# A change to a kernel

A Trainium2 kernel in raw Bass. Each change is traced through the code before it is run; then its result is given, and at the end why.

## The inputs

From the reference program:

~~~python
kernel_name = 'mk_prb_d1_jaxref_r4_a5c8c1'
~~~

The reference program's inputs, by name, type and shape:

~~~text
L0_attn_x: float32 [8, 1024, 256]
L0_attn_Wq: float32 [256, 1024]
L0_attn_bq: float32 [1024]
L0_attn_Wkv: float32 [256, 256]
L0_attn_bkv: float32 [256]
L0_attn_Wo: float32 [1024, 256]
L0_ffn_W_r: float32 [256, 256]
L0_ffn_W_k: float32 [256, 256]
L0_ffn_W_v: float32 [256, 256]
L0_ffn_mu_r: float32 [256]
L0_ffn_mu_k: float32 [256]
~~~

## The kernel

This version passes the check below.

~~~python
import concourse.bass as bass
from concourse import mybir
from contextlib import ExitStack
B, T, E = 8, 1024, 256
H, D = 8, 128
P = 128
CT = E // P
CHUNK = 256
TPC = CHUNK // P
NC = T // CHUNK
NT = T // P
PAIRS = H // 2
STEPS = NT * H
SCALE = float(D) ** -0.5
EPS = 1e-5
MASKED = 1e30
HUGE = 3e38
T_LAG = 3
PV_LAG = 6
XBUF = 4
LEAD = 7
LAST_IT = STEPS + LEAD
PER = TPC * H
def fillers():
    at = {it: [] for it in range(LAST_IT)}
    for c in range(NC):
        turns = {1: ("FK", c, 0), 3: ("Q", c, 3), 7: ("XT", c + 1, 0), 8: ("FV", c, 0), 9: ("KV", c + 1, 0),
                 11: ("Q", c + 1, 0), 12: ("Q", c + 1, 1), 13: ("WO", c, 0), 14: ("Q", c + 1, 2),
                 15: ("KT", c + 1, 0)}
        for i, u in sorted(turns.items()):
            at[c * PER + i].append(u)
        at[c * PER + PER + 5].append(("WO", c, 1))
    for c in range(NC):
        at[c * PER + 6].append(("FR", c, 0))
    return at
FILL = fillers()
START = [("XT", 0, 0), ("KV", 0, 0), ("KT", 0, 0)] + [("Q", 0, p) for p in range(PAIRS - 1)]
SHARED = NT // 2 * H
G_BANK = {u: k % 3 for k, u in enumerate(START)}
for k, u in enumerate([u for it in range(SHARED) for u in FILL[it]]):
    G_BANK[u] = (k + 1) % 3
G_ORDER = [(0, u) for it in range(LEAD, STEPS) for u in FILL[it]]
for lead in range(LEAD):
    G_ORDER += [(0, u) for u in FILL[STEPS + lead]] + [(1, u) for u in FILL[lead]]
G_FIRST = [(None, u) for u in START] + [(0, u) for lead in range(LEAD) for u in FILL[lead]]
def used_before(order, k):
    bank = G_BANK.get(order[k][1], 0)
    for back in range(1, len(order)):
        if G_BANK.get(order[k - back][1], 0) == bank:
            return k - back, order[k - back]
    return None
def t_banks(s):
    n = s // H + 1
    return [(k, min(4, n - k)) for k in range(0, n, 4)]
T_FIRST = [sum(len(t_banks(r)) for r in range(s)) for s in range(STEPS + 1)]
T_BODY = T_FIRST[STEPS]
def build(nc, x_d, wq_d, wkv_d, wo_d, wr_d, wk_d, wv_d, bq_d, bkv_d, mu_d, pet_d, petok_d, out_d):
    F, R = mybir.dt.float32, mybir.dt.float32r
    ALU, ACT = mybir.AluOpType, mybir.ActivationFunctionType
    x_v = x_d.rearrange("b (c t p) e -> (b c) p t e", t=TPC, p=P)
    out_v = out_d.rearrange("b (n p) e -> (b n) p e", p=P)
    with ExitStack() as ctx:
        def sb(name, shape, dt=F):
            return ctx.enter_context(nc.sbuf_tensor(name, shape, dt))
        def pb(name, shape):
            return ctx.enter_context(nc.psum_tensor(name, shape, F))
        def sem(name):
            return ctx.enter_context(nc.semaphore(name))
        wq = [sb(f"wq{i}", [P, CT, H * D], R) for i in range(2)]
        wkv = [sb(f"wkv{i}", [P, CT, 2 * D], R) for i in range(2)]
        wo = [sb(f"wo{i}", [P, H, E], R) for i in range(2)]
        wr = [sb(f"wr{i}", [P, CT, E], R) for i in range(2)]
        wk = [sb(f"wk{i}", [P, CT, E], R) for i in range(2)]
        wv = [sb(f"wv{i}", [P, CT, E], R) for i in range(2)]
        bq = sb("bq", [P, H])
        mu = sb("mu", [P, 4])
        omu = sb("omu", [P, 4])
        bkv = sb("bkv", [P, 2 * D])
        kpos = sb("kpos", [P, NT, D])
        pet = sb("pet", [P, T])
        mask = sb("mask", [P, T])
        ident = sb("ident", [P, P])
        kt = [sb(f"kt{i}", [P, T], R) for i in range(2)]
        v = [sb(f"v{i}", [P, NT, D], R) for i in range(2)]
        xtok = sb("xtok", [P, NC, TPC, E])
        xn = sb("xn", [P, TPC, E])
        stats = sb("stats", [P, TPC, 6])
        mv = sb("mv", [P, TPC, 2])
        rstd = sb("rstd", [P, TPC])
        vare = sb("vare", [P, TPC])
        half = sb("half", [P, TPC])
        xnt = sb("xnt", [P, 2, CT, CHUNK + 1])
        xt = [sb(f"xt{i}", [P, 2, CT, CHUNK], R) for i in range(2)]
        qt = [sb(f"qt{i}", [P, 2, H, CHUNK], R) for i in range(2)]
        qtmp = sb("qtmp", [P, 2, CHUNK])
        mix = sb("mix", [P, CT, CHUNK])
        mh = [sb(f"mh{i}", [P, CT, CHUNK], R) for i in range(2)]
        ka = sb("ka", [P, CT, CHUNK])
        kh = [sb(f"kh{i}", [P, CT, CHUNK], R) for i in range(2)]
        gate = sb("gate", [P, TPC, E])
        gated = sb("gated", [P, TPC, E])
        X = sb("X", [P, XBUF, T])
        bias = sb("bias", [P, XBUF])
        total = sb("total", [P, XBUF])
        rec = sb("rec", [P, XBUF])
        pt = [sb(f"pt{i}", [P, 2, NT, 2 * P], R) for i in range(2)]
        ot = [sb(f"ot{i}", [P, H, P], R) for i in range(2)]
        pS = [pb(f"pS{i}", [P, 2, 512]) for i in range(2)]
        pT = [pb(f"pT{i}", [P, 512]) for i in range(2)]
        pO = pb("pO", [P, 512])
        pG = pb("pG", [P, 512])
        x_loaded = [sem(f"x_loaded{c}") for c in range(NC)]
        small_loaded = sem("small_loaded")
        wa_loaded = sem("wa_loaded")
        wo_loaded = sem("wo_loaded")
        wa_hi = sem("wa_hi")
        wa_lo = sem("wa_lo")
        wo_hi = sem("wo_hi")
        wo_lo = sem("wo_lo")
        consts = sem("consts")
        kpos_ready = sem("kpos_ready")
        filled = {k: sem(f"filled_{k}") for k in ("XT", "KV", "KT", "Q", "FK", "FR", "FV", "WO")}
        bn_done = sem("bn_done")
        var_ready = sem("var_ready")
        rstd_ready = sem("rstd_ready")
        xn_ready = sem("xn_ready")
        xnt_ready = sem("xnt_ready")
        xnt_kept = sem("xnt_kept")
        xnt_zero = sem("xnt_zero")
        xt_hi = sem("xt_hi")
        xt_ready = sem("xt_ready")
        kv_ready = sem("kv_ready")
        kt_hi = sem("kt_hi")
        kt_ready = sem("kt_ready")
        v_hi = sem("v_hi")
        v_ready = sem("v_ready")
        q_sum = sem("q_sum")
        q_hi = sem("q_hi")
        q_ready = sem("q_ready")
        prev_ready = sem("prev_ready")
        mix_ready = sem("mix_ready")
        mix_hi = sem("mix_hi")
        mix_split = sem("mix_split")
        relu_ready = sem("relu_ready")
        square_ready = sem("square_ready")
        ka_hi = sem("ka_hi")
        ka_split = sem("ka_split")
        tanh_ready = sem("tanh_ready")
        gate_ready = sem("gate_ready")
        gated_ready = sem("gated_ready")
        mixed = sem("mixed")
        out_ready = sem("out_ready")
        stored = [sem(f"stored{c}") for c in range(NC)]
        s_filled = sem("s_filled")
        masked = sem("masked")
        exp_done = sem("exp_done")
        rec_ready = sem("rec_ready")
        normed = sem("normed")
        t_filled = sem("t_filled")
        t_hi = sem("t_hi")
        t_lo = sem("t_lo")
        pv_done = sem("pv_done")
        o_hi = sem("o_hi")
        o_lo = sem("o_lo")
        dve_passed = sem("dve_passed")
        pool_passed = sem("pool_passed")
        stage = X[:, :, :].rearrange("p a n -> p (a n)")
        SIZES = [("wq", CT * H * D), ("wkv", CT * 2 * D), ("wr", CT * E), ("wk", CT * E), ("wv", CT * E)]
        OFF = {}
        off = 0
        for name, n in SIZES:
            OFF[name] = (off, n)
            off += n
        W = {"wq": wq, "wkv": wkv, "wr": wr, "wk": wk, "wv": wv}
        def staged(name):
            a, n = OFF[name]
            return stage[:, a:a + n].rearrange("p (t n) -> p t n", t=CT)
        wo_stage = stage[:, 0:H * E].rearrange("p (t n) -> p t n", t=H)
        def chunk_no(b, c):
            return 0 if b is None else b * NC + c
        def g_bank(*u):
            k = G_BANK.get(u, 0)
            return pS[k - 1][:, 1, :] if k else pG[:, :]
        block = ctx.enter_context(nc.Block())
        @block.sync
        def _(sp):
            sp.dma_start(xtok[:, 0, :, :], x_v[0, :, :, :]).then_inc(x_loaded[0], 16)
            for name, src in (("wkv", wkv_d), ("wq", wq_d), ("wk", wk_d), ("wr", wr_d), ("wv", wv_d)):
                sp.dma_start(staged(name), src.rearrange("(t p) n -> p t n", p=P)).then_inc(wa_loaded, 16)
            sp.wait_ge(wa_lo, len(SIZES))
            sp.dma_start(wo_stage, wo_d.rearrange("(t p) n -> p t n", p=P)).then_inc(wo_loaded, 16)
            for c in range(1, NC):
                sp.dma_start(xtok[:, c, :, :], x_v[c, :, :, :]).then_inc(x_loaded[c], 16)
            def store(b, c, t):
                sp.wait_ge(out_ready, b * NT + c * TPC + t + 1)
                sp.dma_start(out_v[bass.ds(b * NT + c * TPC + t, 1), :, :].rearrange("a p e -> (a p) e"),
                             xtok[:, c, t, :]).then_inc(stored[c], 16)
            with sp.Fori(0, B) as b:
                for c in range(NC):
                    for t in range(TPC):
                        store(b, c, t)
                    sp.wait_ge(stored[c], (b + 1) * (16 * TPC))
                    sp.dma_start(xtok[:, c, :, :],
                                 x_v[bass.ds((b * NC + NC + c) % (B * NC), 1), :, :, :]
                                 .rearrange("a p t e -> (a p) t e")).then_inc(x_loaded[c], 16)
            for c in range(NC):
                sp.wait_ge(stored[c], 16 * TPC * B)
                sp.wait_ge(x_loaded[c], 16 * (B + 1))
        @block.gpsimd
        def _(pool):
            pool.dma_start(bkv[:, :], bkv_d).then_inc(small_loaded, 16)
            pool.dma_start(kpos[:, :, :], petok_d.rearrange("(n p) d -> p n d", p=P)).then_inc(small_loaded, 16)
            pool.dma_start(bq[:, :], bq_d).then_inc(small_loaded, 16)
            pool.dma_start(mu[:, :], mu_d).then_inc(small_loaded, 16)
            pool.dma_start(pet[:, :], pet_d).then_inc(small_loaded, 16)
            nc.gpsimd.memset(ident[:, :], 0.0).then_inc(consts, 1)
            nc.gpsimd.memset(half[:, :], -0.5).then_inc(consts, 1)
            nc.gpsimd.memset(mask[:, :], 0.0).then_inc(consts, 1)
            pool.wait_ge(consts, 3)
            nc.gpsimd.affine_select(out=ident[:, :], in_=ident[:, :], compare_op=ALU.not_equal, fill=1.0,
                                    base=0, pattern=[[-1, P]], channel_multiplier=1).then_inc(consts, 1)
            tri = mask[:, T - P:T]
            nc.gpsimd.affine_select(out=tri, in_=tri, compare_op=ALU.is_ge, fill=MASKED,
                                    base=0, pattern=[[-1, P]], channel_multiplier=1).then_inc(consts, 1)
            def inv_std(n):
                pool.wait_ge(var_ready, n + 1)
                nc.gpsimd.tensor_tensor(rstd[:, :], vare[:, :], half[:, :], ALU.pow).then_inc(rstd_ready, 1)
            def split_xt(n, slot):
                pool.wait_ge(xnt_ready, n + 1)
                nc.gpsimd.tensor_tensor(xt[1][:, slot, :, :], xnt[:, slot, :, 1:CHUNK + 1],
                                        xt[0][:, slot, :, :].bitcast(F), ALU.subtract).then_inc(xt_ready, 1)
            def split_v(n, c):
                pool.wait_ge(v_hi, n + 1)
                tiles = slice(c * TPC, (c + 1) * TPC)
                nc.gpsimd.tensor_tensor(v[1][:, tiles, :], xn[:, :, D:2 * D], v[0][:, tiles, :].bitcast(F),
                                        ALU.subtract).then_inc(v_ready, 1)
            def split_q(n, slot, p):
                pool.wait_ge(q_hi, n * PAIRS + p + 1)
                hs = slice(2 * p, 2 * p + 2)
                nc.gpsimd.tensor_tensor(qt[1][:, slot, hs, :], qtmp[:, :, :], qt[0][:, slot, hs, :].bitcast(F),
                                        ALU.subtract).then_inc(q_ready, 1)
            def split_mix(n, which):
                pool.wait_ge(mix_hi, 2 * n + which + 1)
                nc.gpsimd.tensor_tensor(mh[1][:, :, :], mix[:, :, :], mh[0][:, :, :].bitcast(F),
                                        ALU.subtract).then_inc(mix_split, 1)
            def turn(b, it):
                s = it - 1
                if 0 <= s < STEPS:
                    w = (s // H + 1) * P
                    j = s % XBUF
                    pool.wait_ge(rec_ready, b * STEPS + s + 1)
                    pool.sem_inc(pool_passed, 1)
                    nc.gpsimd.tensor_scalar(X[:, j, 0:w], X[:, j, 0:w], rec[:, j:j + 1], 1.0,
                                            ALU.mult, ALU.mult).then_inc(normed, 1)
                c, i = it // PER, it % PER
                if it < STEPS:
                    if i == 0:
                        inv_std(chunk_no(b, c + 1))
                    if i == 2:
                        split_mix(chunk_no(b, c), 1)
                        pool.wait_ge(ka_hi, b * NC + c + 1)
                        nc.gpsimd.tensor_tensor(kh[1][:, :, :], ka[:, :, :], kh[0][:, :, :].bitcast(F),
                                                ALU.subtract).then_inc(ka_split, 1)
                    if i == 14:
                        split_mix(chunk_no(b, c + 1), 0)
                elif it == STEPS + 4:
                    split_v(chunk_no(b, NC), 0)
                for kind, c, p in FILL[it]:
                    if kind == "XT":
                        split_xt(chunk_no(b, c), c % 2)
                    elif kind == "KV" and c < NC:
                        split_v(chunk_no(b, c), c)
                    elif kind == "Q":
                        split_q(chunk_no(b, c), c % 2, p)
                    elif kind == "FK":
                        pool.wait_ge(relu_ready, b * NC + c + 1)
                        nc.gpsimd.tensor_tensor(ka[:, :, :], ka[:, :, :], ka[:, :, :], ALU.mult
                                                ).then_inc(square_ready, 1)
                    elif kind == "FV":
                        pool.wait_ge(gated_ready, b * NC + c + 1)
                        nc.gpsimd.tensor_tensor(xtok[:, c, :, :], xtok[:, c, :, :], gated[:, :, :],
                                                ALU.add).then_inc(mixed, 1)
            inv_std(0)
            split_xt(0, 0)
            split_v(0, 0)
            for p in range(PAIRS - 1):
                split_q(0, 0, p)
            split_mix(0, 0)
            for it in range(LEAD):
                turn(0, it)
            with pool.Fori(0, B) as b:
                for it in range(LEAD, STEPS):
                    turn(b, it)
                for it in range(LEAD):
                    turn(b, STEPS + it)
                    turn(b + 1, it)
        @block.scalar
        def _(act):
            for n, (name, _) in enumerate((("wkv", 0), ("wq", 0), ("wk", 0), ("wr", 0), ("wv", 0))):
                if n == 0:
                    act.wait_ge(wa_loaded, 16 * len(SIZES))
                nc.scalar.copy(W[name][0][:, :, :], staged(name)).then_inc(wa_hi, 1)
            def xt_out(b, c):
                n = chunk_no(b, c)
                slot = c % 2
                act.wait_ge(filled["XT"], n + 1)
                g = g_bank("XT", c, 0).rearrange("p (t n) -> p t n", t=CT)
                if c % NC:
                    nc.scalar.copy(xnt[:, slot, :, 0:1], xnt[:, 1 - slot, :, CHUNK:CHUNK + 1]
                                   ).then_inc(xnt_kept, 1)
                nc.scalar.copy(xt[0][:, slot, :, :], g).then_inc(xt_hi, 1)
                nc.scalar.copy(xnt[:, slot, :, 1:CHUNK + 1], g).then_inc(xnt_ready, 1)
            def kt_out(b, c):
                act.wait_ge(filled["KT"], chunk_no(b, c) + 1)
                k0 = (c % NC) * CHUNK
                nc.scalar.activation(kt[0][:, k0:k0 + CHUNK], g_bank("KT", c, 0)[:, 0:CHUNK], ACT.Copy, scale=-1.0
                                     ).then_inc(kt_hi, 1)
            def v_out(b, c):
                act.wait_ge(kv_ready, 2 * chunk_no(b, c) + 2)
                tiles = slice((c % NC) * TPC, (c % NC + 1) * TPC)
                nc.scalar.copy(v[0][:, tiles, :], xn[:, :, D:2 * D]).then_inc(v_hi, 1)
            def q_out(b, c, p):
                act.wait_ge(q_sum, (chunk_no(b, c) * PAIRS + p) * 2 + 2)
                nc.scalar.copy(qt[0][:, c % 2, 2 * p:2 * p + 2, :], qtmp[:, :, :]).then_inc(q_hi, 1)
            def mix_out(n, which):
                act.wait_ge(mix_ready, (2 * n + which + 1) * CT)
                nc.scalar.copy(mh[0][:, :, :], mix[:, :, :]).then_inc(mix_hi, 1)
            def turn(b, it):
                first = it - PV_LAG
                if 0 <= first < STEPS and first % 2 == 0:
                    pair = first // 2
                    act.wait_ge(pv_done, b * (STEPS // 2) + pair + 1)
                    h = first % H
                    if h == 0 and not (isinstance(b, int) and pair == 0):
                        act.wait_ge(filled["WO"], b * NT + first // H)
                    nc.scalar.copy(ot[0][:, h:h + 2, :],
                                   pO[:, 0:2 * P].rearrange("p (h q) -> p h q", h=2)).then_inc(o_hi, 1)
                s = it - T_LAG
                if 0 <= s < STEPS:
                    half_q = slice((s % 2) * P, (s % 2 + 1) * P)
                    for m, (k, nk) in enumerate(t_banks(s)):
                        u = T_FIRST[s] + m
                        act.wait_ge(t_filled, b * T_BODY + u + 1)
                        nc.scalar.copy(pt[0][:, (s // 2) % 2, k:k + nk, half_q],
                                       pT[u % 2][:, 0:nk * P].rearrange("p (k q) -> p k q", k=nk)
                                       ).then_inc(t_hi, 1)
                s = it - 1
                if 0 <= s < STEPS:
                    w = (s // H + 1) * P
                    j = s % XBUF
                    act.wait_ge(masked, b * STEPS + s + 1)
                    nc.scalar.activation(X[:, j, 0:w], X[:, j, 0:w], ACT.Exp, bias=bias[:, j:j + 1],
                                         scale=-1.0, accum_out=total[:, j:j + 1]).then_inc(exp_done, 1)
                for kind, c, p in FILL[it]:
                    if kind == "XT":
                        xt_out(b, c)
                    elif kind == "KT":
                        if c == NC:
                            act.wait_ge(s_filled, (b + 1) * STEPS)
                        kt_out(b, c)
                    elif kind == "KV" and c < NC:
                        v_out(b, c)
                    elif kind == "FK":
                        act.wait_ge(filled["FK"], b * NC + c + 1)
                        nc.scalar.activation(ka[:, :, :], g_bank(kind, c, p).rearrange("p (t n) -> p t n", t=CT),
                                             ACT.Relu).then_inc(relu_ready, 1)
                    elif kind == "FR":
                        act.wait_ge(filled["FR"], b * NC + c + 1)
                        nc.scalar.activation(gate[:, :, :], g_bank(kind, c, p).rearrange("p (t n) -> p t n", t=TPC),
                                             ACT.Tanh, scale=0.5).then_inc(tanh_ready, 1)
                    elif kind == "Q":
                        q_out(b, c, p)
                c, i = it // PER, it % PER
                if it < STEPS:
                    if i == 2:
                        mix_out(chunk_no(b, c), 1)
                        act.wait_ge(square_ready, b * NC + c + 1)
                        nc.scalar.copy(kh[0][:, :, :], ka[:, :, :]).then_inc(ka_hi, 1)
                    if i == 14:
                        act.wait_ge(filled["FR"], b * NC + c + 1)
                        mix_out(chunk_no(b, c + 1), 0)
                elif it == STEPS + 4:
                    act.wait_ge(pv_done, (b + 1) * (STEPS // 2))
                    v_out(b, NC)
            xt_out(None, 0)
            kt_out(None, 0)
            v_out(None, 0)
            for p in range(PAIRS - 1):
                q_out(None, 0, p)
            mix_out(0, 0)
            act.wait_ge(wo_loaded, 16)
            nc.scalar.copy(wo[0][:, :, :], wo_stage).then_inc(wo_hi, 1)
            for it in range(LEAD):
                turn(0, it)
            with act.Fori(0, B) as b:
                for it in range(LEAD, STEPS):
                    turn(b, it)
                for it in range(LEAD):
                    turn(b, STEPS + it)
                    turn(b + 1, it)
        @block.vector
        def _(dve):
            def norm_stats(n, slot, b):
                dve.wait_ge(x_loaded[slot], 16 if b is None else 16 * ((b + 1) if slot else (b + 2)))
                for t in range(TPC):
                    nc.vector.bn_stats(stats[:, t, :], xtok[:, slot, t, :]).then_inc(bn_done, 1)
                dve.wait_ge(bn_done, n * 2 * TPC + TPC)
                dve.sem_inc(dve_passed, 1)
                for t in range(TPC):
                    nc.vector.bn_aggr(mv[:, t, :], stats[:, t, :]).then_inc(bn_done, 1)
                dve.wait_ge(bn_done, n * 2 * TPC + 2 * TPC)
                nc.vector.tensor_scalar_add(vare[:, :], mv[:, :, 1], EPS).then_inc(var_ready, 1)
            def norm_apply(n, slot):
                dve.wait_ge(rstd_ready, n + 1)
                for t in range(TPC):
                    nc.vector.tensor_scalar(xn[:, t, :], xtok[:, slot, t, :], mv[:, t, 0:1], rstd[:, t:t + 1],
                                            ALU.subtract, ALU.mult).then_inc(xn_ready, 1)
            def kv_out(b, c):
                n = chunk_no(b, c)
                dve.wait_ge(filled["KV"], chunk_no(b, c) + 1)
                g = g_bank("KV", c, 0).rearrange("p (t n) -> p t n", t=TPC)
                tiles = slice((c % NC) * TPC, (c % NC + 1) * TPC)
                nc.vector.tensor_tensor(xn[:, :, 0:D], g[:, :, 0:D], kpos[:, tiles, :], ALU.add
                                        ).then_inc(kv_ready, 1)
                nc.vector.tensor_tensor(xn[:, :, D:2 * D], g[:, :, D:2 * D],
                                        bkv[:, D:2 * D].rearrange("p (a n) -> p a n", a=1).broadcast_to((P, TPC, D)),
                                        ALU.add).then_inc(kv_ready, 1)
            def kt_out(b, c):
                dve.wait_ge(kt_hi, chunk_no(b, c) + 1)
                k0 = (c % NC) * CHUNK
                nc.vector.scalar_tensor_tensor(kt[1][:, k0:k0 + CHUNK], g_bank("KT", c, 0)[:, 0:CHUNK], -1.0,
                                               kt[0][:, k0:k0 + CHUNK].bitcast(F), ALU.mult, ALU.subtract
                                               ).then_inc(kt_ready, 1)
            def q_out(b, c, p):
                n = chunk_no(b, c)
                dve.wait_ge(filled["Q"], chunk_no(b, c) * PAIRS + p + 1)
                if b is not None or p:
                    dve.wait_ge(q_ready, n * PAIRS + p)
                t0 = (c % NC) * CHUNK
                for i in range(2):
                    h = 2 * p + i
                    nc.vector.scalar_tensor_tensor(qtmp[:, i, :], g_bank("Q", c, p)[:, i * CHUNK:(i + 1) * CHUNK], bq[:, h:h + 1],
                                                   pet[:, t0:t0 + CHUNK], ALU.add, ALU.add).then_inc(q_sum, 1)
            def token_mix(n, slot, which):
                n = 2 * n + which
                x_now = xnt[:, slot, :, 1:CHUNK + 1]
                x_before = xnt[:, slot, :, 0:CHUNK]
                for t in range(CT):
                    m = (1 - which) * CT + t
                    nc.vector.tensor_scalar(mix[:, t, :], x_before[:, t, :], omu[:, m:m + 1], None, ALU.mult
                                            ).then_inc(prev_ready, 1)
                dve.wait_ge(prev_ready, n * CT + CT)
                for t in range(CT):
                    m = (1 - which) * CT + t
                    nc.vector.scalar_tensor_tensor(mix[:, t, :], x_now[:, t, :], mu[:, m:m + 1], mix[:, t, :],
                                                   ALU.mult, ALU.add).then_inc(mix_ready, 1)
            norm_stats(0, 0, None)
            dve.wait_ge(small_loaded, 80)
            nc.vector.tensor_scalar(omu[:, :], mu[:, :], -1.0, 1.0, ALU.mult, ALU.add).then_inc(kpos_ready, 1)
            nc.vector.tensor_tensor(kpos[:, :, :], kpos[:, :, :],
                                    bkv[:, 0:D].rearrange("p (a n) -> p a n", a=1).broadcast_to((P, NT, D)),
                                    ALU.add).then_inc(kpos_ready, 1)
            nc.vector.memset(xnt[:, 0, :, 0:1], 0.0).then_inc(xnt_zero, 1)
            norm_apply(0, 0)
            for n, name in enumerate(("wkv", "wq", "wk", "wr", "wv")):
                dve.wait_ge(wa_hi, n + 1)
                nc.vector.tensor_tensor(W[name][1][:, :, :], staged(name), W[name][0][:, :, :].bitcast(F),
                                        ALU.subtract).then_inc(wa_lo, 1)
            dve.wait_ge(kpos_ready, 2)
            kv_out(None, 0)
            kt_out(None, 0)
            for p in range(PAIRS - 1):
                q_out(None, 0, p)
            dve.wait_ge(xnt_ready, 1)
            dve.wait_ge(xnt_zero, 1)
            token_mix(0, 0, 0)
            dve.wait_ge(wo_hi, 1)
            nc.vector.tensor_tensor(wo[1][:, :, :], wo_stage, wo[0][:, :, :].bitcast(F), ALU.subtract
                                    ).then_inc(wo_lo, 1)
            dve.wait_ge(wo_lo, 1)
            dve.wait_ge(consts, 5)
            def turn(b, it):
                first_row = isinstance(b, int)
                first = it - PV_LAG
                if 0 <= first < STEPS and first % 2 == 0:
                    pair = first // 2
                    dve.wait_ge(o_hi, b * (STEPS // 2) + pair + 1)
                    h = first % H
                    nc.vector.tensor_tensor(ot[1][:, h:h + 2, :],
                                            pO[:, 0:2 * P].rearrange("p (h q) -> p h q", h=2),
                                            ot[0][:, h:h + 2, :].bitcast(F), ALU.subtract).then_inc(o_lo, 1)
                s = it - T_LAG
                if 0 <= s < STEPS:
                    half_q = slice((s % 2) * P, (s % 2 + 1) * P)
                    for m, (k, nk) in enumerate(t_banks(s)):
                        u = T_FIRST[s] + m
                        dve.wait_ge(t_hi, b * T_BODY + u + 1)
                        nc.vector.tensor_tensor(pt[1][:, (s // 2) % 2, k:k + nk, half_q],
                                                pT[u % 2][:, 0:nk * P].rearrange("p (k q) -> p k q", k=nk),
                                                pt[0][:, (s // 2) % 2, k:k + nk, half_q].bitcast(F),
                                                ALU.subtract).then_inc(t_lo, 1)
                for kind, c, p in FILL[it]:
                    n = chunk_no(b, c)
                    if kind == "XT":
                        if c == NC:
                            nc.vector.memset(xnt[:, 0, :, 0:1], 0.0).then_inc(xnt_zero, 1)
                    elif kind == "KV":
                        kv_out(b, c)
                    elif kind == "KT":
                        kt_out(b, c)
                    elif kind == "Q":
                        q_out(b, c, p)
                    elif kind == "FR":
                        dve.wait_ge(tanh_ready, n + 1)
                        nc.vector.tensor_scalar(gate[:, :, :], gate[:, :, :], 0.5, 0.5, ALU.mult, ALU.add
                                                ).then_inc(gate_ready, 1)
                    elif kind == "FV":
                        dve.wait_ge(gate_ready, n + 1)
                        dve.wait_ge(filled["FV"], n + 1)
                        nc.vector.tensor_tensor(gated[:, :, :], g_bank(kind, c, p).rearrange("p (t n) -> p t n", t=TPC),
                                                gate[:, :, :], ALU.mult).then_inc(gated_ready, 1)
                    elif kind == "WO":
                        dve.wait_ge(mixed, n + 1)
                        dve.wait_ge(filled["WO"], b * NT + c * TPC + p + 1)
                        nc.vector.tensor_tensor(xtok[:, c, p, :], g_bank(kind, c, p)[:, 0:E], xtok[:, c, p, :], ALU.add
                                                ).then_inc(out_ready, 1)
                c, i = it // PER, it % PER
                if it < STEPS:
                    n = chunk_no(b, c)
                    if i == 0:
                        norm_stats(chunk_no(b, c + 1), (c + 1) % NC, b)
                    elif i == 1:
                        dve.wait_ge(mix_split, 2 * n + 1)
                        token_mix(n, c % 2, 1)
                    elif i == 5:
                        dve.wait_ge(v_ready, n + 1)
                        dve.wait_ge(filled["KT"], n + 1)
                        norm_apply(chunk_no(b, c + 1), (c + 1) % NC)
                    elif i == 13:
                        n = chunk_no(b, c + 1)
                        dve.wait_ge(mix_split, 2 * n)
                        dve.wait_ge(xnt_ready, n + 1)
                        if c == NC - 1:
                            dve.wait_ge(xnt_zero, b + 2)
                        token_mix(n, (c + 1) % 2, 0)
                s = it
                if s < STEPS:
                    qi = s // H
                    w = (qi + 1) * P
                    j = s % XBUF
                    if qi < 4:
                        scores = pS[s % 2][:, 0, 0:w]
                        m = mask[:, T - w:T]
                        o = X[:, j, 0:w]
                    else:
                        scores = pS[s % 2][:, :, 0:w // 2]
                        m = mask[:, T - w:T].rearrange("p (a n) -> p a n", a=2)
                        o = X[:, j, 0:w].rearrange("p (a n) -> p a n", a=2)
                    if s >= XBUF:
                        dve.wait_ge(t_filled, b * T_BODY + T_FIRST[s - XBUF + 1])
                    elif not first_row:
                        dve.wait_ge(t_filled, (b - 1) * T_BODY + T_FIRST[STEPS + s - XBUF + 1])
                    dve.wait_ge(s_filled, b * STEPS + s + 1)
                    dve.sem_inc(dve_passed, 1)
                    nc.vector.tensor_tensor_reduce(out=o, in0=scores, in1=m, scale=SCALE, scalar=HUGE,
                                                   op0=ALU.add, op1=ALU.min,
                                                   accum_out=bias[:, j:j + 1]).then_inc(masked, 1)
                s = it - 1
                if 0 <= s < STEPS:
                    j = s % XBUF
                    dve.wait_ge(exp_done, b * STEPS + s + 1)
                    nc.vector.reciprocal(rec[:, j:j + 1], total[:, j:j + 1]).then_inc(rec_ready, 1)
            for it in range(LEAD):
                turn(0, it)
            with dve.Fori(0, B) as b:
                for it in range(LEAD, STEPS):
                    turn(b, it)
                for it in range(LEAD):
                    turn(b, STEPS + it)
                    turn(b + 1, it)
        @block.tensor
        def _(pe):
            PASSES = ((0, 0), (0, 1), (1, 0))
            def product(out, terms, start=True):
                n = len(terms) * len(PASSES)
                k = 0
                for a, m in terms:
                    for i, j in PASSES:
                        last = nc.tensor.matmul(out, a[i], m[j], start=start and k == 0, stop=k == n - 1)
                        k += 1
                return last
            def wait_emptied(b, u):
                kind, c, p = u
                n = chunk_no(b, c)
                if kind == "XT":
                    pe.wait_ge(xnt_ready, n + 1)
                elif kind == "KV":
                    pe.wait_ge(kv_ready, 2 * n + 2)
                elif kind == "KT":
                    pe.wait_ge(kt_ready, n + 1)
                elif kind == "Q":
                    pe.wait_ge(q_sum, (n * PAIRS + p) * 2 + 2)
                elif kind == "FK":
                    pe.wait_ge(relu_ready, n + 1)
                elif kind == "FR":
                    pe.wait_ge(tanh_ready, n + 1)
                elif kind == "FV":
                    pe.wait_ge(gated_ready, n + 1)
                else:
                    pe.wait_ge(out_ready, b * NT + c * TPC + p + 1)
            def fill(b, u, row, place):
                kind, c, p = u
                out = g_bank(kind, c, p)
                if row is None:
                    k = [x for _, x in G_FIRST].index(u)
                    found = used_before(G_FIRST, k)
                    if found and found[0] >= 0:
                        wait_emptied(*found[1])
                else:
                    found, (rows, before) = used_before(G_ORDER, G_ORDER.index((place, u)))
                    if found >= 0 or rows:
                        wait_emptied(row + rows - (found < 0), before)
                n = chunk_no(b, c)
                slot = c % 2
                if kind == "XT":
                    pe.wait_ge(xn_ready, n * TPC + TPC)
                    for ct in range(CT):
                        for t in range(TPC):
                            o = ct * CHUNK + t * P
                            last = nc.tensor.transpose(out[:, o:o + P], xn[:, t, ct * P:(ct + 1) * P], ident[:, :])
                elif kind == "KV":
                    pe.wait_ge(xt_ready, n + 1)
                    for t in range(TPC):
                        last = product(out[:, t * 2 * D:(t + 1) * 2 * D],
                                       [([x[:, slot, ct, t * P:(t + 1) * P] for x in xt],
                                         [w[:, ct, :] for w in wkv]) for ct in range(CT)])
                elif kind == "KT":
                    pe.wait_ge(kv_ready, 2 * n + 2)
                    for t in range(TPC):
                        last = nc.tensor.transpose(out[:, t * P:(t + 1) * P], xn[:, t, 0:D], ident[:, :])
                elif kind == "Q":
                    for i in range(2):
                        h = 2 * p + i
                        last = product(out[:, i * CHUNK:(i + 1) * CHUNK],
                                       [([w[:, ct, h * D:(h + 1) * D] for w in wq],
                                         [x[:, slot, ct, :] for x in xt]) for ct in range(CT)])
                elif kind == "FK":
                    pe.wait_ge(mix_split, (b * NC + c) * 2 + 1)
                    for j in range(CT):
                        last = product(out[:, j * CHUNK:(j + 1) * CHUNK],
                                       [([w[:, ct, j * P:(j + 1) * P] for w in wk],
                                         [m[:, ct, :] for m in mh]) for ct in range(CT)])
                elif kind == "FR":
                    pe.wait_ge(mix_split, (b * NC + c) * 2 + 2)
                    for t in range(TPC):
                        last = product(out[:, t * E:(t + 1) * E],
                                       [([m[:, ct, t * P:(t + 1) * P] for m in mh],
                                         [w[:, ct, :] for w in wr]) for ct in range(CT)])
                elif kind == "FV":
                    pe.wait_ge(ka_split, b * NC + c + 1)
                    for t in range(TPC):
                        last = product(out[:, t * E:(t + 1) * E],
                                       [([m[:, ct, t * P:(t + 1) * P] for m in kh],
                                         [w[:, ct, :] for w in wv]) for ct in range(CT)])
                elif kind == "WO":
                    pe.wait_ge(o_lo, (b * NT + c * TPC + p + 1) * PAIRS)
                    last = product(out[:, 0:E], [([o[:, h, :] for o in ot], [w[:, h, :] for w in wo])
                                                for h in range(H)])
                last.then_inc(filled[kind], 1)
            def turn(b, it, row=None, place=0):
                first_row = isinstance(b, int)
                first = it - PV_LAG
                if 0 <= first < STEPS and first % 2 == 0:
                    pair = first // 2
                    nk = first // H + 1
                    if first % PER == 0:
                        pe.wait_ge(v_ready, b * NC + first // PER + 1)
                    if pair or not first_row:
                        pe.wait_ge(o_lo, b * (STEPS // 2) + pair)
                    pe.wait_ge(t_lo, b * T_BODY + T_FIRST[first + 2])
                    last = product(pO[:, 0:2 * P],
                                   [([x[:, k, :] for x in v], [x[:, pair % 2, k, :] for x in pt])
                                    for k in range(nk)])
                    last.then_inc(pv_done, 1)
                s = it - T_LAG
                if 0 <= s < STEPS:
                    pe.wait_ge(normed, b * STEPS + s + 1)
                    for m, (k, nk) in enumerate(t_banks(s)):
                        u = T_FIRST[s] + m
                        if u >= 2 or not first_row:
                            pe.wait_ge(t_lo, b * T_BODY + u - 1)
                        for i in range(nk):
                            last = nc.tensor.transpose(pT[u % 2][:, i * P:(i + 1) * P],
                                                       X[:, s % XBUF, (k + i) * P:(k + i + 1) * P],
                                                       ident[:, :])
                        last.then_inc(t_filled, 1)
                for u in FILL[it]:
                    fill(b, u, row, place)
                s = it
                if s < STEPS:
                    qi, h = s // H, s % H
                    c, t = qi // TPC, qi % TPC
                    w = (qi + 1) * P
                    n = chunk_no(b, c)
                    if s % PER == 0:
                        pe.wait_ge(kt_ready, n + 1)
                    if t == 0 and h % 2 == 0:
                        pe.wait_ge(q_ready, n * PAIRS + h // 2 + 1)
                    if s >= 2 or not first_row:
                        pe.wait_ge(masked, b * STEPS + s - 1)
                    if SHARED <= s < SHARED + 2:
                        wait_emptied(b, [u for it in range(SHARED) for u in FILL[it]
                                         if G_BANK[u] == s - SHARED + 1][-1])
                    halves = 1 if qi < 4 else 2
                    wn = w // halves
                    for a in range(halves):
                        last = product(pS[s % 2][:, a, 0:wn],
                                       [([q[:, c % 2, h, t * P:(t + 1) * P] for q in qt],
                                         [k[:, a * wn:(a + 1) * wn] for k in kt])])
                    last.then_inc(s_filled, 1)
            pe.wait_ge(consts, 5)
            fill(None, START[0], None, 0)
            pe.wait_ge(wa_lo, len(SIZES))
            for u in START[1:]:
                fill(None, u, None, 0)
            for it in range(LEAD):
                turn(0, it)
            pe.wait_ge(wo_lo, 1)
            with pe.Fori(0, B) as b:
                for it in range(LEAD, STEPS):
                    turn(b, it, b, 0)
                for it in range(LEAD):
                    turn(b, STEPS + it, b, 0)
                    turn(b + 1, it, b, 1)
def _positions():
    import numpy as np
    pos = np.arange(T, dtype=np.float32)[:, None]
    inv = np.exp(np.float32(-np.log(10000.0)) * np.arange(0, D, 2, dtype=np.float32) / np.float32(D))
    ang = (pos * inv.astype(np.float32)[None, :]).astype(np.float32)
    pe = np.zeros((T, D), np.float32)
    pe[:, 0::2] = np.sin(ang)
    pe[:, 1::2] = np.cos(ang)
    return pe
def kernel(L0_attn_x, L0_attn_Wq, L0_attn_bq, L0_attn_Wkv, L0_attn_bkv, L0_attn_Wo, L0_ffn_W_r, L0_ffn_W_k,
           L0_ffn_W_v, L0_ffn_mu_r, L0_ffn_mu_k):
    import numpy as np
    import concourse.bacc as bacc
    from concourse.bass_utils import run_bass_kernel_spmd
    pe = _positions()
    arrays = {
        "x": np.asarray(L0_attn_x),
        "wq": np.asarray(L0_attn_Wq),
        "wkv": np.asarray(L0_attn_Wkv),
        "wo": np.asarray(L0_attn_Wo),
        "wr": np.asarray(L0_ffn_W_r).T,
        "wk": np.asarray(L0_ffn_W_k).T,
        "wv": np.asarray(L0_ffn_W_v).T,
        "bq": np.asarray(L0_attn_bq).reshape(H, D).T,
        "bkv": np.tile(np.asarray(L0_attn_bkv)[None, :], (P, 1)),
        "mu": np.concatenate([np.asarray(L0_ffn_mu_r).reshape(CT, P), np.asarray(L0_ffn_mu_k).reshape(CT, P)]).T,
        "pet": pe.T,
        "petok": pe,
    }
    arrays = {name: np.ascontiguousarray(a) for name, a in arrays.items()}
    nc = bacc.Bacc("TRN2", target_bir_lowering=False, num_devices=1)
    args = [nc.dram_tensor(name + "_dram", a.shape, mybir.dt.from_np(a.dtype), kind="ExternalInput").ap()
            for name, a in arrays.items()]
    out = nc.dram_tensor("out_dram", (B, T, E), mybir.dt.float32, kind="ExternalOutput").ap()
    build(nc, *args, out)
    r = run_bass_kernel_spmd(nc, [{name + "_dram": a for name, a in arrays.items()}], core_ids=[0])
    return r.results[0]["out_dram"]
~~~

## The check

Each version is built for the chip and then run in the instruction-level simulator with its race detector on. The run must end, and the outputs must be finite and agree with the reference within bounds. A version can fail by a data race, a semaphore race, a deadlock, NaN or inf, wrong values, a read of memory that it has not written, or a refusal by the build. The simulator fills memory that was never written with NaN and refuses most reads of bytes that still belong to an earlier tile.

## Change 1, to the kernel above

~~~diff
--- before.py
+++ after.py
@@ -18,6 +18,7 @@
 T_LAG = 3
 PV_LAG = 6
 XBUF = 4
+MIX_AT = 13
 LEAD = 7
 LAST_IT = STEPS + LEAD
 PER = TPC * H
@@ -146,7 +147,6 @@
         ka_hi = sem("ka_hi")
         ka_split = sem("ka_split")
         tanh_ready = sem("tanh_ready")
-        gate_ready = sem("gate_ready")
         gated_ready = sem("gated_ready")
         mixed = sem("mixed")
         out_ready = sem("out_ready")
@@ -234,10 +234,10 @@
                 tiles = slice(c * TPC, (c + 1) * TPC)
                 nc.gpsimd.tensor_tensor(v[1][:, tiles, :], xn[:, :, D:2 * D], v[0][:, tiles, :].bitcast(F),
                                         ALU.subtract).then_inc(v_ready, 1)
-            def split_q(n, slot, p):
+            def split_q(n, slot, p, i):
                 pool.wait_ge(q_hi, n * PAIRS + p + 1)
-                hs = slice(2 * p, 2 * p + 2)
-                nc.gpsimd.tensor_tensor(qt[1][:, slot, hs, :], qtmp[:, :, :], qt[0][:, slot, hs, :].bitcast(F),
+                h = 2 * p + i
+                nc.gpsimd.tensor_tensor(qt[1][:, slot, h, :], qtmp[:, i, :], qt[0][:, slot, h, :].bitcast(F),
                                         ALU.subtract).then_inc(q_ready, 1)
             def split_mix(n, which):
                 pool.wait_ge(mix_hi, 2 * n + which + 1)
@@ -252,6 +252,9 @@
                     pool.sem_inc(pool_passed, 1)
                     nc.gpsimd.tensor_scalar(X[:, j, 0:w], X[:, j, 0:w], rec[:, j:j + 1], 1.0,
                                             ALU.mult, ALU.mult).then_inc(normed, 1)
+                for kind, c, p in FILL[it - 1] if it else []:
+                    if kind == "Q":
+                        split_q(chunk_no(b, c), c % 2, p, 1)
                 c, i = it // PER, it % PER
                 if it < STEPS:
                     if i == 0:
@@ -261,7 +264,7 @@
                         pool.wait_ge(ka_hi, b * NC + c + 1)
                         nc.gpsimd.tensor_tensor(kh[1][:, :, :], ka[:, :, :], kh[0][:, :, :].bitcast(F),
                                                 ALU.subtract).then_inc(ka_split, 1)
-                    if i == 14:
+                    if i == MIX_AT + 1:
                         split_mix(chunk_no(b, c + 1), 0)
                 elif it == STEPS + 4:
                     split_v(chunk_no(b, NC), 0)
@@ -271,20 +274,13 @@
                     elif kind == "KV" and c < NC:
                         split_v(chunk_no(b, c), c)
                     elif kind == "Q":
-                        split_q(chunk_no(b, c), c % 2, p)
-                    elif kind == "FK":
-                        pool.wait_ge(relu_ready, b * NC + c + 1)
-                        nc.gpsimd.tensor_tensor(ka[:, :, :], ka[:, :, :], ka[:, :, :], ALU.mult
-                                                ).then_inc(square_ready, 1)
-                    elif kind == "FV":
-                        pool.wait_ge(gated_ready, b * NC + c + 1)
-                        nc.gpsimd.tensor_tensor(xtok[:, c, :, :], xtok[:, c, :, :], gated[:, :, :],
-                                                ALU.add).then_inc(mixed, 1)
+                        split_q(chunk_no(b, c), c % 2, p, 0)
             inv_std(0)
             split_xt(0, 0)
             split_v(0, 0)
             for p in range(PAIRS - 1):
-                split_q(0, 0, p)
+                split_q(0, 0, p, 0)
+                split_q(0, 0, p, 1)
             split_mix(0, 0)
             for it in range(LEAD):
                 turn(0, it)
@@ -322,6 +318,13 @@
             def q_out(b, c, p):
                 act.wait_ge(q_sum, (chunk_no(b, c) * PAIRS + p) * 2 + 2)
                 nc.scalar.copy(qt[0][:, c % 2, 2 * p:2 * p + 2, :], qtmp[:, :, :]).then_inc(q_hi, 1)
+            def mix_before(n, slot, which):
+                if which or not isinstance(n, int):
+                    act.wait_ge(mix_split, 2 * n + which)
+                for t in range(CT):
+                    m = (1 - which) * CT + t
+                    nc.scalar.activation(mix[:, t, :], xnt[:, slot, t, 0:CHUNK], ACT.Copy,
+                                         scale=omu[:, m:m + 1]).then_inc(prev_ready, 1)
             def mix_out(n, which):
                 act.wait_ge(mix_ready, (2 * n + which + 1) * CT)
                 nc.scalar.copy(mh[0][:, :, :], mix[:, :, :]).then_inc(mix_hi, 1)
@@ -364,6 +367,8 @@
                         act.wait_ge(filled["FK"], b * NC + c + 1)
                         nc.scalar.activation(ka[:, :, :], g_bank(kind, c, p).rearrange("p (t n) -> p t n", t=CT),
                                              ACT.Relu).then_inc(relu_ready, 1)
+                        act.wait_ge(relu_ready, b * NC + c + 1)
+                        nc.scalar.activation(ka[:, :, :], ka[:, :, :], ACT.Square).then_inc(square_ready, 1)
                     elif kind == "FR":
                         act.wait_ge(filled["FR"], b * NC + c + 1)
                         nc.scalar.activation(gate[:, :, :], g_bank(kind, c, p).rearrange("p (t n) -> p t n", t=TPC),
@@ -372,11 +377,18 @@
                         q_out(b, c, p)
                 c, i = it // PER, it % PER
                 if it < STEPS:
+                    if i == 0:
+                        mix_before(chunk_no(b, c), c % 2, 1)
+                    if i == MIX_AT - 1:
+                        act.wait_ge(xnt_ready, chunk_no(b, c + 1) + 1)
+                        if c == NC - 1:
+                            act.wait_ge(xnt_zero, b + 2)
+                        mix_before(chunk_no(b, c + 1), (c + 1) % 2, 0)
                     if i == 2:
                         mix_out(chunk_no(b, c), 1)
                         act.wait_ge(square_ready, b * NC + c + 1)
                         nc.scalar.copy(kh[0][:, :, :], ka[:, :, :]).then_inc(ka_hi, 1)
-                    if i == 14:
+                    if i == MIX_AT + 1:
                         act.wait_ge(filled["FR"], b * NC + c + 1)
                         mix_out(chunk_no(b, c + 1), 0)
                 elif it == STEPS + 4:
@@ -387,6 +399,10 @@
             v_out(None, 0)
             for p in range(PAIRS - 1):
                 q_out(None, 0, p)
+            act.wait_ge(xnt_ready, 1)
+            act.wait_ge(xnt_zero, 1)
+            act.wait_ge(kpos_ready, 1)
+            mix_before(0, 0, 0)
             mix_out(0, 0)
             act.wait_ge(wo_loaded, 16)
             nc.scalar.copy(wo[0][:, :, :], wo_stage).then_inc(wo_hi, 1)
@@ -435,7 +451,7 @@
                 n = chunk_no(b, c)
                 dve.wait_ge(filled["Q"], chunk_no(b, c) * PAIRS + p + 1)
                 if b is not None or p:
-                    dve.wait_ge(q_ready, n * PAIRS + p)
+                    dve.wait_ge(q_ready, 2 * (n * PAIRS + p))
                 t0 = (c % NC) * CHUNK
                 for i in range(2):
                     h = 2 * p + i
@@ -444,11 +460,6 @@
             def token_mix(n, slot, which):
                 n = 2 * n + which
                 x_now = xnt[:, slot, :, 1:CHUNK + 1]
-                x_before = xnt[:, slot, :, 0:CHUNK]
-                for t in range(CT):
-                    m = (1 - which) * CT + t
-                    nc.vector.tensor_scalar(mix[:, t, :], x_before[:, t, :], omu[:, m:m + 1], None, ALU.mult
-                                            ).then_inc(prev_ready, 1)
                 dve.wait_ge(prev_ready, n * CT + CT)
                 for t in range(CT):
                     m = (1 - which) * CT + t
@@ -471,8 +482,6 @@
             kt_out(None, 0)
             for p in range(PAIRS - 1):
                 q_out(None, 0, p)
-            dve.wait_ge(xnt_ready, 1)
-            dve.wait_ge(xnt_zero, 1)
             token_mix(0, 0, 0)
             dve.wait_ge(wo_hi, 1)
             nc.vector.tensor_tensor(wo[1][:, :, :], wo_stage, wo[0][:, :, :].bitcast(F), ALU.subtract
@@ -510,15 +519,15 @@
                         kt_out(b, c)
                     elif kind == "Q":
                         q_out(b, c, p)
-                    elif kind == "FR":
+                    elif kind == "FV":
                         dve.wait_ge(tanh_ready, n + 1)
-                        nc.vector.tensor_scalar(gate[:, :, :], gate[:, :, :], 0.5, 0.5, ALU.mult, ALU.add
-                                                ).then_inc(gate_ready, 1)
-                    elif kind == "FV":
-                        dve.wait_ge(gate_ready, n + 1)
                         dve.wait_ge(filled["FV"], n + 1)
-                        nc.vector.tensor_tensor(gated[:, :, :], g_bank(kind, c, p).rearrange("p (t n) -> p t n", t=TPC),
-                                                gate[:, :, :], ALU.mult).then_inc(gated_ready, 1)
+                        nc.vector.scalar_tensor_tensor(gated[:, :, :], gate[:, :, :], 1.0,
+                                                       g_bank(kind, c, p).rearrange("p (t n) -> p t n", t=TPC),
+                                                       ALU.add, ALU.mult).then_inc(gated_ready, 1)
+                        dve.wait_ge(gated_ready, n + 1)
+                        nc.vector.scalar_tensor_tensor(xtok[:, c, :, :], gated[:, :, :], 0.5, xtok[:, c, :, :],
+                                                       ALU.mult, ALU.add).then_inc(mixed, 1)
                     elif kind == "WO":
                         dve.wait_ge(mixed, n + 1)
                         dve.wait_ge(filled["WO"], b * NT + c * TPC + p + 1)
@@ -530,18 +539,13 @@
                     if i == 0:
                         norm_stats(chunk_no(b, c + 1), (c + 1) % NC, b)
                     elif i == 1:
-                        dve.wait_ge(mix_split, 2 * n + 1)
                         token_mix(n, c % 2, 1)
                     elif i == 5:
                         dve.wait_ge(v_ready, n + 1)
                         dve.wait_ge(filled["KT"], n + 1)
                         norm_apply(chunk_no(b, c + 1), (c + 1) % NC)
-                    elif i == 13:
+                    elif i == MIX_AT:
                         n = chunk_no(b, c + 1)
-                        dve.wait_ge(mix_split, 2 * n)
-                        dve.wait_ge(xnt_ready, n + 1)
-                        if c == NC - 1:
-                            dve.wait_ge(xnt_zero, b + 2)
                         token_mix(n, (c + 1) % 2, 0)
                 s = it
                 if s < STEPS:
@@ -704,8 +708,8 @@
                     n = chunk_no(b, c)
                     if s % PER == 0:
                         pe.wait_ge(kt_ready, n + 1)
-                    if t == 0 and h % 2 == 0:
-                        pe.wait_ge(q_ready, n * PAIRS + h // 2 + 1)
+                    if t == 0:
+                        pe.wait_ge(q_ready, n * H + h + 1)
                     if s >= 2 or not first_row:
                         pe.wait_ge(masked, b * STEPS + s - 1)
                     if SHARED <= s < SHARED + 2:
~~~

### Trace

1. The diff, hunk by hunk.
 - `MIX_AT = 13` is a constant; `gate_ready` is removed.
 - Pool: `split_q` takes `i` and splits one head, so `q_ready` gets two increments per pair. Half 0 stays in the `FILL[it]` loop; half 1 moves to the next turn, after the `normed` instruction. Pool's FK square and FV add are removed.
 - ACT: `mix_before` writes `mix` from `xnt` and `omu` and increments `prev_ready`; it is called at i == 0, i == 12 and in the prologue. `ACT.Square` is applied to `ka` in place.
 - DVE: `q_out` waits `q_ready` at `2 * (n * PAIRS + p)`; `token_mix` loses its first half and its waits; the gate scaling is folded into FV, which now also writes `xtok` and increments `mixed`.
 - PE: the wait becomes `q_ready >= n * H + h + 1` when t == 0.

2. `mix` on ACT. Who still reads `mix` when `mix_before` overwrites it? `act.wait_ge(mix_split, 2 * n + which)` means split number 2n+which-1 has finished on Pool. That split waited `mix_hi`, so ACT's copy is done too. For n=0, which=0 there is no earlier reader. For n=0, which=1 the wait is 1, met by the prologue's `split_mix(0, 0)`. At it=12, n=1, the wait is 2, met by Pool's turn 2. DVE's second half waits `prev_ready >= n*CT + CT`; prologue value 2, then 4 at it=1. This closes on `mix_split` and `prev_ready`.

3. `xnt` and `omu`. DVE's `memset(xnt[:, 0, :, 0:1], 0.0)` at it=55 now follows a read by another engine. The last such read is `mix_before(2, 0, 1)` at it=32, and DVE's `token_mix` at it=33 waited on its `prev_ready`, so DVE is ordered after it. The new column is waited for by `act.wait_ge(xnt_zero, b + 2)` at it=60. In the prologue, `omu` is covered by `kpos_ready >= 1`; `omu` is the first of two increments on the DVE queue, which the Trainium skill's TensorE page calls strict FIFO. ACT's own `xnt` writes are covered by `xnt_ready`.

4. `ka`. Relu increments `relu_ready`, ACT waits for it, Square increments `square_ready`, and the copy to `kh[0]` waits for that at i == 2. Does the next Relu overwrite `ka` while Pool still reads it? PE's FV waits `ka_split`, PE's next FK comes after that FV, and ACT's Relu waits `filled["FK"]`. Closed.

5. Gate and `xtok`. `gated = (gate + 1.0) * g`, then `0.5 * gated + xtok`, equals the former `(0.5*gate + 0.5) * g + xtok`. The first instruction has one PSUM input and one SBUF input, which the PSUM page of the Trainium skill allows. The second waits on `gated_ready`, and WO waits on `mixed`. The values stay the same up to rounding.

6. `q_ready` counts. The prologue makes 3 pairs × 2 = 6. Turn 3 contains `("Q", 0, 3)`: DVE waits 2*(0+3) = 6, met. Pool half 0 in turn 3 makes 7; half 1 in turn 4 makes 8. PE at s=6 wants 7 and at s=7 wants 8. The counts fit through turn 10.

7. Order between Pool and DVE in consecutive Q turns. `turns` has `11: ("Q", c + 1, 0), 12: ("Q", c + 1, 1)`, so for c=0 Q units sit at it=11 and it=12. Does half 1 of the first arrive before DVE needs it?
 - Turn 11: DVE's `q_out(0, 1, 0)` waits 2*(1*4+0) = 8, met. It fills `qtmp`; ACT copies it and increments `q_hi`. Pool's turn 11 does half 0, so `q_ready` = 9. At the end of turn 11 DVE computes the reciprocal for s=10, so `rec_ready` = 11.
 - Turn 12, DVE: the `FILL` loop comes before the mask and the reciprocal. `q_out(0, 1, 1)` waits `q_ready >= 2*(4+1) = 10`.
 - The tenth increment is `split_q(chunk_no(b, c), c % 2, p, 1)` from `FILL[it - 1]` with it=12. In Pool's turn 12 that line stands after `pool.wait_ge(rec_ready, b * STEPS + s + 1)` with s = it-1 = 11, that is `rec_ready >= 12`.
 - The twelfth `rec_ready` comes from DVE's turn 12, `s = it - 1` = 11, at the very end of that turn: `nc.vector.reciprocal(rec[:, j:j + 1], total[:, j:j + 1])`. It lies behind the blocked `q_out`.
 So DVE waits for Pool's half 1, and Pool waits for DVE's reciprocal of step 11.

8. Can anything else supply either increment? `q_ready` is incremented only in `split_q`, and Pool runs its stream in program order; by turn 12 it has done 6 + 2 + 1 = 9. `rec_ready` has a single source; DVE's turns 1 to 11 give s=0..10, exactly 11. Neither wait can be met by timing. In the code before the change, the full split of pair 0 belonged to Pool's turn 11, whose wait was `rec_ready >= 11`, satisfied at the end of DVE's turn 11, ahead of DVE's turn 12. Moving half 1 across the normalisation closes the cycle.

9. Does the run reach it=12? Turn 3's Q is followed by no Q at turn 4, so half 1 there only needs `rec_ready >= 4`, which DVE's turn 4 gives without waiting for that half. PE's s=7 wait of 8 comes later and is met. DVE's FV at it=8 needs `tanh_ready` from turn 6 and `filled["FV"]`, which needs `ka_split` from Pool's turn 2. ACT's `mix_before` at it=12 needs `mix_split >= 2`, from turn 2. Nothing blocks earlier.

10. Operand checks on the rest. `qt[1][:, slot, h, :]` and `qtmp[:, i, :]` are both [128, 256] in SBUF, legal on Pool. `qtmp` is overwritten only after both halves, by the doubled wait. `ACT.Copy` with `scale=omu[:, m:m + 1]` is a per-partition scale, which the ScalarE page gives as a `[128,1]` operand. No race or refusal was found.

11. Weighing: the circular wait at it=12 of the first batch holds on every schedule. No earlier race, NaN or wrong value was found. The forecast is a hang, with DVE stopped at `q_ready >= 10` and Pool stopped at `rec_ready >= 12`.

Verdict before the run: it deadlocks (chance of passing: 3 in 100).

### Result

The version deadlocked.

~~~text
DeadlockException: Deadlock detected!
simulate(): machine quiescent with 8 timeline(s) still parked — deadlock:
  Core 0: DVE waits for PL, PL waits for DVE.
  The program has branches, so an instruction said to be still to come may never run.
  Core 0: DVE is stuck at I-2216 (TensorScalarPtr, kernel.py:458): q_ready (Sem137) is 9 and must be >= 10. PL I-302 (TensorTensor, kernel.py:240) adds 1 on each pass of its loop, and PL is stuck in that loop at I-306; 31 more instructions would add to it.
  Core 0: PL is stuck at I-306 (EventSemaphore, just before kernel.py:253): rec_ready (Sem157) is 11 and must be >= 12. DVE I-2119 (Reciprocal, kernel.py:576) adds 1 on each pass of its loop, and DVE is stuck in that loop at I-2216; 63 more instructions would add to it.
  Core 0: PE is stuck at I-3932 (EventSemaphore, just before kernel.py:697): normed (Sem158) is 11 and must be >= 12. PL I-266 (TensorScalarPtr, kernel.py:253) adds 1 on each pass of its loop, and PL is stuck in that loop at I-306; 63 more instructions would add to it.
  Core 0: ACT is stuck at I-955 (TensorCopy, kernel.py:320): q_sum (Sem135) is 10 and must be >= 12. DVE I-2192 (TensorScalarPtr, kernel.py:458) adds 1 on each pass of its loop, and DVE is stuck in that loop at I-2216; 31 more instructions would add to it.
  Core 0: SP is stuck at I-6382 (FusedRegOps, just before kernel.py:196): out_ready (Sem149) is 0 and must be >= 1. DVE I-2236 (TensorTensor, kernel.py:534) would
~~~

## Trying a fix

Steps 7 and 8 found this cycle. The message shows it: DVE stuck with q_ready 9 of 10, PL stuck with rec_ready 11 of 12. A repair can free Pool's second half from turn 12's reciprocal wait; running that loop first keeps the split by head.

~~~diff
--- before.py
+++ after.py
@@ -245,4 +245,7 @@
                                         ALU.subtract).then_inc(mix_split, 1)
             def turn(b, it):
+                for kind, c, p in FILL[it - 1] if it else []:
+                    if kind == "Q":
+                        split_q(chunk_no(b, c), c % 2, p, 1)
                 s = it - 1
                 if 0 <= s < STEPS:
@@ -253,7 +256,4 @@
                     nc.gpsimd.tensor_scalar(X[:, j, 0:w], X[:, j, 0:w], rec[:, j:j + 1], 1.0,
                                             ALU.mult, ALU.mult).then_inc(normed, 1)
-                for kind, c, p in FILL[it - 1] if it else []:
-                    if kind == "Q":
-                        split_q(chunk_no(b, c), c % 2, p, 1)
                 c, i = it // PER, it % PER
                 if it < STEPS:
~~~

Half 1 waits only for the q_hi count that half 0 already waited for in the previous turn, so it cannot block there. q_ready reaches 10 before Pool asks for the twelfth rec_ready, and each later pair of Q turns has the same order. All counts and buffers stay as they were. The remaining risk is a fault beyond turn 12 that the hang hid, in the new mix, gate or xtok paths; their ordering holds when followed through the batch loop. Chance of passing: 90 in 100.

The patched version passed the check.

The run confirms that the cycle at turn 12 is gone and that no fault behind it fails the check; the patched version was not run on a chip. The patch cures the fault. It keeps the split by head and PE's per-head waits, but gives up the normalisation between the two halves: outside the batch seam, where the previous batch's turn `STEPS + 4` stands between them, half 1 now follows half 0 directly. No other place needs mending.

## Why change 1 failed

The rule is that two engines stop for good when each waits for an increment that stands in the other's program order behind the other's blocked wait, and nothing else supplies either increment. It comes from the code's program order and counts. Before the change the whole pair was split in Pool's turn 11, behind a wait for only `rec_ready >= 11`, which the end of DVE's turn 11 satisfies. The cycle holds on every schedule, so a chip would hang too (not run); the Trainium skill's page on debugging hangs lists unsatisfiable semaphore waits as a cause.

The trace in hindsight. Step 7 decided it, by setting DVE's "`q_ready >= 2*(4+1) = 10`" beside Pool's `rec_ready >= 12` and placing the twelfth reciprocal behind the blocked `q_out`. Step 8 excluded any other source of either increment. The first result bears out step 9, since nothing blocked before turn 12. PE's stop at `normed` and ACT's at `q_sum` follow from the cycle. The trace named no second fault, and the patched version, which leaves the `mix`, `ka` and `xtok` lines as the change wrote them, passed.

To carry over. When part of a producer's work moves to its next turn, check which wait now stands in front of it, and whether the consumer meets that wait only after its own next use of the single buffer; test the turns that follow each other directly.
